# A change to a kernel

A Trainium2 kernel in Tile. Each change is traced through the code before it is run; then its result is given, and at the end why.

## The inputs

From the reference program:

~~~python
kernel_name = 'mk_recurrent_d2_jaxref_r8_4f5700'
~~~

The reference program's inputs, by name, type and shape:

~~~text
L0_attn_x: float32 [16, 256, 128]
L0_attn_Wq: float32 [128, 512]
L0_attn_Wk: float32 [128, 512]
L0_attn_Wv: float32 [128, 128]
L0_attn_Wg: float32 [128, 128]
L0_attn_Wgk1: float32 [128, 16]
L0_attn_Wgk2: float32 [16, 512]
L0_attn_bgk2: float32 [512]
L0_attn_Wo: float32 [128, 128]
L0_attn_gnw: float32 [32]
L0_ffn_Wg: float32 [8, 128]
L0_ffn_W1: float32 [8, 512, 128]
L0_ffn_b1: float32 [8, 512]
L0_ffn_Wo: float32 [128, 256]
L0_ffn_bo: float32 [128]
L1_attn_w_qkv: float32 [128, 384]
L1_attn_w_proj: float32 [128, 128]
L1_ffn_router_w: float32 [16, 128]
L1_ffn_router_bias: float32 [16]
L1_ffn_bank_mag: float32 [16, 128, 256]
L1_ffn_bank_freq: float32 [16, 128, 256]
L1_ffn_bank_phase: float32 [16, 256]
L1_ffn_bank_down: float32 [16, 256, 128]
L1_ffn_norm_w: float32 [128]
~~~

## The kernel

This version passes the check below. Parts that the changes do not touch are left out, as marked.

~~~python
import itertools
import math
from contextlib import ExitStack
import concourse.bass as bass
import concourse.tile as tile
from concourse import mybir
from concourse._compat import with_exitstack
from concourse.masks import make_causal_mask, make_identity, make_lower_triangular, make_upper_triangular
F32 = mybir.dt.float32
I32 = mybir.dt.int32
BF16 = mybir.dt.bfloat16
AF = mybir.ActivationFunctionType
ALU = mybir.AluOpType
AX = mybir.AxisListType
PSUM = bass.MemoryType.PSUM
P = 128
D = 128
SEQ = 256
CH = 64
BT = 512
NTL = BT // P
NSQ = BT // SEQ
GH, DK, DV = 4, 128, 32
LOW = 16
E0, H0 = 8, 256
AH, AD = 16, 8
E1, H1 = 16, 256
CPB = 8
NCH1 = E1 * H1 // P
NT32 = 4096 // P
SLT = (2 * 4096 + E1 * (P - 1)) // P
WROW = 2 * H1 + 2 * D + 2
AHEAD = 12
NEG = -3.0e38
INV2PI = 1.0 / (2.0 * math.pi)
TWOPI = 6.283185
MAGIC = 12582912.0
LN_EXP = "natural_log_exp_and_others"
TRIG = "silu_and_others"
def bc(ap, shape):
    return ap.to_broadcast(shape)
def ib(ap, n):
    s = list(ap.shape)
    return ap.unsqueeze(len(s)).to_broadcast(s + [n])
@with_exitstack
def two_layer_kernel(
    ctx: ExitStack,
    tc: tile.TileContext,
# ... lines 49 to 52 left out
):
    nc = tc.nc
    NT = x.shape[0]
    NB = NT // BT
    cst = ctx.enter_context(tc.tile_pool(name="cst", bufs=1, side="left"))
    xv = x.rearrange("(b t p) d -> b p t d", p=P, t=NTL)
    ov = out.rearrange("(b t p) d -> b p t d", p=P, t=NTL)
    xs = [cst.tile([P, NTL, D], F32, tag=f"x{b}", name=f"x{b}") for b in range(NB)]
    nc.sync.dma_start(xs[0], xv[0])
    c0 = ctx.enter_context(ExitStack())
    keep = c0.enter_context(tc.tile_pool(name="keep", bufs=1, side="right"))
    wp = c0.enter_context(tc.tile_pool(name="wl0", bufs=1, side="right"))
    sb_wq = wp.tile([P, GH * DK], F32, name="sb_wq")
    sb_wk = wp.tile([P, GH * DK], F32, name="sb_wk")
    sb_wvg = wp.tile([P, 2 * D], F32, name="sb_wvg")
    sb_wgk1 = wp.tile([P, LOW], F32, name="sb_wgk1")
    sb_wgk2 = wp.tile([LOW + 1, GH * DK], F32, name="sb_wgk2")
    sb_wo = wp.tile([P, D], F32, name="sb_wo")
    sb_gnw = wp.tile([P, DV], F32, name="sb_gnw")
    sb_wg0 = wp.tile([P, E0], F32, name="sb_wg0")
    sb_w1 = wp.tile([P, E0, 2 * H0], F32, name="sb_w1")
    sb_b1 = wp.tile([P, E0, 4], F32, name="sb_b1")
    sb_wo0 = wp.tile([P, H0 // P, D], F32, name="sb_wo0")
    sb_bo = wp.tile([P, D], F32, name="sb_bo")
    nc.scalar.dma_start(sb_wgk1, wgk1)
    nc.scalar.dma_start(sb_wgk2, wgk2b)
    nc.scalar.dma_start(sb_wvg, wvg)
    nc.scalar.dma_start(sb_wg0, wg0)
    nc.sync.dma_start(sb_wk, wk)
    nc.sync.dma_start(sb_wq, wq)
    nc.scalar.dma_start(sb_wo, wo)
    nc.gpsimd.dma_start(sb_gnw, gnw.partition_broadcast(P))
    for b in range(1, NB):
        nc.sync.dma_start(xs[b], xv[b])
    nc.sync.dma_start(sb_w1[:, 0:4, :], w1[:, 0:4, :])
    nc.sync.dma_start(sb_w1[:, 4:8, :], w1[:, 4:8, :])
    nc.sync.dma_start(sb_b1, b1)
    nc.sync.dma_start(sb_wo0, wo0.rearrange("(c p) d -> p c d", p=P))
    nc.gpsimd.dma_start(sb_bo, bo.partition_broadcast(P))
    ident = cst.tile([P, P], F32, name="ident")
    make_identity(nc, ident)
    upper = cst.tile([P, P], F32, name="upper")
    make_upper_triangular(nc, upper, val=1.0 / 16.0, diag=True)
    nc.gpsimd.memset(upper[0:CH, CH:P], 0.0)
    lower = cst.tile([P, P], F32, name="lower")
    make_lower_triangular(nc, lower, val=1.0 / 16.0, diag=False)
    nc.gpsimd.memset(lower[CH:P, 0:CH], 0.0)
    causal = cst.tile([P, P], F32, name="causal")
    make_causal_mask(nc, causal, mask_val=NEG)
    mhalf = cst.tile([P, 16], F32, name="mhalf")
    nc.gpsimd.memset(mhalf, -0.5)
    rev = cst.tile([P, 16], F32, name="rev")
    nc.gpsimd.iota(rev, pattern=[[-1, 16]], base=16, channel_multiplier=0, allow_small_or_imprecise_dtypes=True)
    hmask = cst.tile([P, 4], F32, name="hmask")
    nc.vector.tensor_reduce(
        hmask, ident.rearrange("p (r j d) -> p j r d", r=4, j=4), AX.XY, ALU.add
    )
    def rsqrt_(pool, out_, var, mul, eps, tag):
        n = out_.free_size()
        t = pool.tile([P, n], F32, tag=tag, name=tag)
        nc.gpsimd.tensor_scalar(t, var, mul, eps, ALU.mult, ALU.add)
        nc.gpsimd.tensor_tensor(out_, t, mhalf[:, :n], ALU.pow)
    def layernorm_T(pool, ps, xb, xnT, xn=None):
        mv = pool.tile([P, NTL, 2], F32, tag="mv", name="mv")
        for t in range(NTL):
            st = pool.tile([P, 6], F32, tag="st", name="st")
            nc.vector.bn_stats(st, xb[:, t, :])
            nc.vector.bn_aggr(mv[:, t, :], st)
        rs = pool.tile([P, NTL], F32, tag="rs", name="rs")
        rsqrt_(pool, rs, mv[:, :, 1], 1.0, 1e-5, "lnv")
        if xn is None:
            xn = pool.tile([P, NTL, D], F32, tag="xn", name="xn")
        pt = ps.tile([P, NTL, P], F32, tag="ps", name="pt")
        for t in range(NTL):
            nc.vector.tensor_scalar(
                xn[:, t, :], xb[:, t, :], mv[:, t, 0:1], rs[:, t : t + 1], ALU.subtract, ALU.mult
            )
            nc.tensor.transpose(pt[:, t, :], xn[:, t, :], ident)
        nc.scalar.copy(xnT, pt.rearrange("p t k -> p (t k)"))
    def top_one(pool, s, ne, oh, m, tag):
        nc.vector.tensor_reduce(m, s, AX.X, ALU.max)
        cand = pool.tile([P, NTL, ne], F32, tag=tag + "c", name=tag + "c")
        nc.vector.tensor_tensor(cand, s, ib(m, ne), ALU.is_equal)
        nc.vector.tensor_tensor(
            cand, cand, bc(rev[:, 16 - ne : 16].unsqueeze(1), [P, NTL, ne]), ALU.mult
        )
        cm = pool.tile([P, NTL], F32, tag=tag + "m", name=tag + "m")
        nc.vector.tensor_reduce(cm, cand, AX.X, ALU.max)
        nc.vector.tensor_tensor(oh, cand, ib(cm, ne), ALU.is_equal)
    def combine_two(pool, comb, oh1, oh2, w1_, w2_, ne, tag):
        tmp = pool.tile([P, NTL, ne], F32, tag=tag, name=tag)
        nc.vector.tensor_tensor(comb, oh1, ib(w1_, ne), ALU.mult)
        nc.vector.tensor_tensor(tmp, oh2, ib(w2_, ne), ALU.mult)
        nc.vector.tensor_tensor(comb, comb, tmp, ALU.add)
    l0 = []
    with ExitStack() as cg:
        big = cg.enter_context(tc.tile_pool(name="gbig", bufs=2, side="right"))
        wk_ = cg.enter_context(tc.tile_pool(name="gwk", bufs=2, side="right"))
        ps = cg.enter_context(tc.tile_pool(name="gps", bufs=6, space=PSUM))
        pa = cg.enter_context(tc.tile_pool(name="gpa", bufs=2, space=PSUM))
        a_bufs = []
        for i in range(2):
            a_sb = big.tile([P, GH, P], F32, tag=f"a{i}", name=f"a{i}", bufs=1)
            nc.gpsimd.memset(a_sb, 0.0)
            a_bufs.append(a_sb)
        nc.scalar.preload_act_table_set(LN_EXP)
        for b in range(NB):
            xnT = keep.tile([P, BT], F32, tag=f"xnT{b}", name=f"xnT{b}")
            s_sb = keep.tile([P, NTL, D], F32, tag=f"s{b}", name=f"s{b}")
            comb = keep.tile([P, NTL, E0], F32, tag=f"comb{b}", name=f"comb{b}")
            l0.append((xnT, s_sb, comb))
            layernorm_T(wk_, ps, xs[b], xnT)
            lowT = wk_.tile([LOW + 1, BT], F32, tag="lowT", name="lowT")
            nc.gpsimd.memset(lowT, 1.0)
            p_low = ps.tile([P, BT], F32, tag="ps", name="p_low")
            nc.tensor.matmul(p_low[:LOW, :], sb_wgk1, xnT, start=True, stop=True)
            nc.scalar.copy(lowT[0:LOW, :], p_low[:LOW, :])
            gk = big.tile([P, NTL, GH * DK], F32, tag="gk", name="gk")
            for t in range(NTL):
                pz = ps.tile([P, BT], F32, tag="ps", name="pz")
                nc.tensor.matmul(pz, lowT[:, t * P : (t + 1) * P], sb_wgk2, start=True, stop=True)
                sp = wk_.tile([P, BT], F32, tag="tmp", name="sp", bufs=4)
                nc.scalar.activation(sp, pz, AF.Abs)
                nc.scalar.activation(sp, sp, AF.Exp, scale=-1.0)
                nc.scalar.activation(sp, sp, AF.Ln, bias=1.0)
                nc.vector.scalar_tensor_tensor(gk[:, t, :], pz, 0.0, sp, ALU.min, ALU.subtract)
            v = wk_.tile([P, NTL, D], F32, tag="v", name="v")
            gt = wk_.tile([P, NTL * GH, DV], F32, tag="gt", name="gt")
            sg = wk_.tile([P, NTL * GH, DV], F32, tag="sg", name="sg")
            gtv = gt.rearrange("p (t h) v -> p t (h v)", t=NTL)
            for u in range(NTL // 2):
                pvg = ps.tile([P, 2, 2 * D], F32, tag="ps", name="pvg")
                for k in range(2):
                    t = 2 * u + k
                    nc.tensor.matmul(pvg[:, k, :], xnT[:, t * P : (t + 1) * P], sb_wvg, start=True, stop=True)
                nc.vector.tensor_copy(v[:, 2 * u : 2 * u + 2, :], pvg[:, :, 0:D])
                nc.scalar.copy(gtv[:, 2 * u : 2 * u + 2, :], pvg[:, :, D : 2 * D])
            nc.scalar.activation(sg, gt, AF.Exp, scale=-1.0)
            nc.vector.tensor_scalar(sg, sg, 1.0, None, ALU.add)
            nc.vector.reciprocal(sg, sg)
            nc.gpsimd.tensor_tensor(sg, sg, gt, ALU.mult)
            nc.gpsimd.tensor_tensor(sg, sg, bc(sb_gnw.unsqueeze(1), [P, NTL * GH, DV]), ALU.mult)
            plg = ps.tile([P, NTL, E0], F32, tag="ps", name="plg")
            for t in range(NTL):
                nc.tensor.matmul(plg[:, t, :], xnT[:, t * P : (t + 1) * P], sb_wg0, start=True, stop=True)
            sc = wk_.tile([P, NTL, E0], F32, tag="sc", name="sc")
            mx = wk_.tile([P, NTL], F32, tag="mx", name="mx")
            nc.vector.tensor_reduce(mx, plg, AX.X, ALU.max)
            nc.vector.tensor_tensor(sc, plg, ib(mx, E0), ALU.subtract)
            nc.scalar.activation(sc, sc, AF.Exp)
            sm = wk_.tile([P, NTL], F32, tag="sm", name="sm")
            nc.vector.tensor_reduce(sm, sc, AX.X, ALU.add)
            nc.vector.reciprocal(sm, sm)
            nc.vector.tensor_tensor(sc, sc, ib(sm, E0), ALU.mult)
            oh1 = wk_.tile([P, NTL, E0], F32, tag="oh1", name="oh1")
            oh2 = wk_.tile([P, NTL, E0], F32, tag="oh2", name="oh2")
            tv1 = wk_.tile([P, NTL], F32, tag="tv1", name="tv1")
            tv2 = wk_.tile([P, NTL], F32, tag="tv2", name="tv2")
# ... lines 211 to 213 left out
            den = wk_.tile([P, NTL], F32, tag="den", name="den")
            nc.vector.tensor_tensor(den, tv1, tv2, ALU.add)
            nc.vector.tensor_scalar(den, den, 1e-9, None, ALU.add)
            nc.vector.reciprocal(den, den)
            nc.vector.tensor_tensor(tv1, tv1, den, ALU.mult)
            nc.vector.tensor_tensor(tv2, tv2, den, ALU.mult)
            combine_two(wk_, comb, oh1, oh2, tv1, tv2, E0, "cmb")
            kg = big.tile([P, NTL, GH * DK], F32, tag="kg", name="kg")
            for t in range(NTL):
                pd = ps.tile([P, GH * DK], F32, tag="ps", name="pd")
                nc.tensor.matmul(pd, lower, gk[:, t, :], start=True, stop=True)
                nc.scalar.activation(kg[:, t, :], pd, AF.Exp)
                pk = ps.tile([P, GH * DK], F32, tag="ps", name="pk")
                nc.tensor.matmul(pk, xnT[:, t * P : (t + 1) * P], sb_wk, start=True, stop=True)
                nc.vector.tensor_tensor(kg[:, t, :], pk, kg[:, t, :], ALU.mult)
            qg = big.tile([P, GH, BT], F32, tag="qg", name="qg")
            ki = big.tile([P, GH, BT], F32, tag="ki", name="ki")
            gl = wk_.tile([P, GH, BT // CH], F32, tag="gl", name="gl")
            for h in range(GH):
                hs = slice(h * DK, (h + 1) * DK)
                pg = ps.tile([P, BT], F32, tag="ps", name="pg")
                for t in range(NTL):
                    nc.tensor.matmul(pg[:, t * P : (t + 1) * P], gk[:, t, hs], upper, start=True, stop=True)
                nc.scalar.activation(qg[:, h, :], pg, AF.Exp)
                nc.scalar.activation(ki[:, h, :], pg, AF.Exp, scale=-1.0)
                nc.vector.tensor_copy(gl[:, h, :], qg[:, h, CH - 1 : BT : CH])
                pq = ps.tile([P, BT], F32, tag="ps", name="pq")
                nc.tensor.matmul(pq, sb_wq[:, hs], xnT, start=True, stop=True)
                nc.vector.scalar_tensor_tensor(qg[:, h, :], pq, DK**-0.5, qg[:, h, :], ALU.mult, ALU.mult)
                pk = ps.tile([P, BT], F32, tag="ps", name="pk2")
                nc.tensor.matmul(pk, sb_wk[:, hs], xnT, start=True, stop=True)
                nc.vector.tensor_tensor(ki[:, h, :], pk, ki[:, h, :], ALU.mult)
            states = [None]
            for c in range(SEQ // CH - 1):
                pds = ps.tile([P, NSQ, GH, DV], F32, tag="ps", name="pds")
                for s in range(NSQ):
                    t = s * (SEQ // P) + c // 2
                    r = slice((c % 2) * CH, (c % 2 + 1) * CH)
                    for h in range(GH):
                        nc.tensor.matmul(
                            pds[:, s, h, :], kg[r, t, h * DK : (h + 1) * DK], v[r, t, h * DV : (h + 1) * DV],
                            start=True, stop=True,
                        )
                st = wk_.tile([P, NSQ, GH, DV], F32, tag=f"S{c}", name=f"S{c}")
                if c == 0:
                    nc.vector.tensor_copy(st, pds)
                else:
                    glv = gl.rearrange("p h (s c) -> p s h c", s=NSQ)[:, :, :, c]
                    nc.vector.tensor_tensor(st, states[-1], ib(glv, DV), ALU.mult)
                    nc.vector.tensor_tensor(st, st, pds, ALU.add)
                states.append(st)
            po = pa.tile([P, NTL, GH, DV], F32, tag="po", name="po")
            for t in range(NTL):
                s, ck = t // (SEQ // P), 2 * (t % (SEQ // P))
                pA = ps.tile([P, GH, P], F32, tag="ps", name="pA")
                for h in range(GH):
                    nc.tensor.matmul(
                        pA[:, h, :], ki[:, h, t * P : (t + 1) * P], qg[:, h, t * P : (t + 1) * P],
                        start=True, stop=True,
                    )
                a_sb = a_bufs[t % 2]
                nc.vector.copy_predicated(a_sb, bc(upper.bitcast(I32).unsqueeze(1), [P, GH, P]), pA)
                for h in range(GH):
                    nc.tensor.matmul(
                        po[:, t, h, :], a_sb[:, h, :], v[:, t, h * DV : (h + 1) * DV],
                        start=True, stop=False, skip_group_check=True,
                    )
                    for k in range(2):
                        st = states[ck + k]
                        if st is None:
                            continue
                        lo = t * P + k * CH
                        nc.tensor.matmul(
                            po[k * CH : (k + 1) * CH, t, h, :], qg[:, h, lo : lo + CH], st[:, s, h, :],
                            start=False, stop=True, skip_group_check=True,
                        )
            sq = wk_.tile([P, NTL * GH, DV], F32, tag="tmp", name="sq", bufs=4)
            pov = po.rearrange("p t h v -> p (t h) v")
            nc.scalar.activation(sq, pov, AF.Square)
            ss = wk_.tile([P, NTL * GH], F32, tag="ss", name="ss")
            nc.vector.tensor_reduce(ss, sq, AX.X, ALU.add)
            rs = wk_.tile([P, NTL * GH], F32, tag="rso", name="rso")
            rsqrt_(wk_, rs, ss, 1.0 / DV, 1e-5, "rsv")
            y = wk_.tile([P, NTL * GH, DV], F32, tag="y", name="y")
            nc.vector.tensor_tensor(y, pov, ib(rs, DV), ALU.mult)
            nc.vector.tensor_tensor(y, y, sg, ALU.mult)
            yf = y.rearrange("p (t h) v -> p t (h v)", t=NTL)
            pt = ps.tile([P, NTL, P], F32, tag="ps", name="pyt")
            for t in range(NTL):
                nc.tensor.transpose(pt[:, t, :], yf[:, t, :], ident)
            yT = wk_.tile([P, NTL, P], F32, tag="yT", name="yT")
            nc.scalar.copy(yT, pt)
            p_s = ps.tile([P, NTL, D], F32, tag="ps", name="p_s")
            for t in range(NTL):
                nc.tensor.matmul(p_s[:, t, :], yT[:, t, :], sb_wo, start=True, stop=True)
            nc.scalar.copy(s_sb, p_s)
    w1p = ctx.enter_context(tc.tile_pool(name="wl1", bufs=1, side="left"))
    sb_wqkv = w1p.tile([P, 3 * D], F32, name="sb_wqkv")
    sb_wproj = w1p.tile([P, D], F32, name="sb_wproj")
    sb_wr = w1p.tile([P, E1], F32, name="sb_wr")
    sb_br = w1p.tile([P, E1], F32, name="sb_br")
    sb_nw = w1p.tile([P, D], F32, name="sb_nw")
# ... lines 316 to 323 left out
    dram = ctx.enter_context(tc.tile_pool(name="dram", bufs=1, space=bass.MemoryType.DRAM))
    xsd = dram.tile([SLT * P, D], F32, name="xsd")
    osd = dram.tile([SLT * P, D], F32, name="osd")
    bank = dram.tile([E1, P, WROW], F32, name="bank")
# ... lines 328 to 333 left out
    zero = w1p.tile([P, D], F32, name="zero")
    nc.gpsimd.memset(zero, 0.0)
    nc.sync.dma_start(xsd.rearrange("(j p) d -> p j d", p=P), bc(zero.unsqueeze(1), [P, SLT, D]))
    with ExitStack() as cf:
        wk_ = cf.enter_context(tc.tile_pool(name="fwk", bufs=2, side="right"))
        ps = cf.enter_context(tc.tile_pool(name="fps", bufs=5, space=PSUM))
        pp = cf.enter_context(tc.tile_pool(name="fpp", bufs=3, space=PSUM))
        EG = 2
        for b in range(NB):
            xnT, s_sb, comb = l0[b]
            csum = wk_.tile([P, NTL], F32, tag="csum", name="csum")
            nc.vector.tensor_reduce(csum, comb, AX.X, ALU.add)
            acc = wk_.tile([P, NTL, D], F32, tag="acc", name="acc")
            for t in range(NTL):
                nc.vector.tensor_scalar(acc[:, t, :], sb_bo, csum[:, t : t + 1], None, ALU.mult)
            for e0 in range(0, E0, EG):
                gts = []
                for e in range(e0, e0 + EG):
                    for c in range(2):
                        pb = ps.tile([P, BT], F32, tag="ps", name="pb")
# ... lines 354 to 356 left out
                        sb = wk_.tile([P, BT], F32, tag="sgb", name="sgb", bufs=4)
                        nc.scalar.activation(sb, pb, AF.Sigmoid, bias=sb_b1[:, e, 2 + c : 3 + c])
                        p_a = ps.tile([P, BT], F32, tag="ps", name="p_a")
                        nc.tensor.matmul(p_a, sb_w1[:, e, c * P : (c + 1) * P], xnT, start=True, stop=True)
                        gT = wk_.tile([P, BT], F32, tag="gT", name="gT", bufs=12)
# ... lines 362 to 365 left out
                for u in range(NTL // 2):
                    pe = pp.tile([P, 2, EG, D], F32, tag="pe", name="pe")
# ... lines 368 to 382 left out
            sl = wk_.tile([P, NTL, D], F32, tag="sl", name="sl")
# ... lines 384 to 388 left out
    scale = 1.0 / math.sqrt(AD)
    rp = ctx.enter_context(tc.tile_pool(name="route", bufs=1))
    wgt = rp.tile([P, 2, NT32], F32, name="wgt")
    dst = [rp.tile([P, NT32], I32, name=f"dst{c}") for c in range(2)]
    emap = rp.tile([1, SLT], I32, name="emap")
    with ExitStack() as c1:
        kp = c1.enter_context(tc.tile_pool(name="l1keep", bufs=1))
        xnTs = [kp.tile([P, BT], F32, name=f"xnT1{b}") for b in range(NB)]
        xns = [kp.tile([P, NTL, D], F32, name=f"xn1{b}") for b in range(NB)]
        s_sbs = xns
        sb_wqk = []
        for name, c0_ in (("q", 0), ("k", D)):
            wa = kp.tile([P, 4, 32], F32, name=f"w{name}a")
            wb = kp.tile([P, 4, 32], F32, name=f"w{name}b")
# ... lines 403 to 409 left out
        mrow = kp.tile([P, 4], F32, name="mrow")
# ... lines 411 to 413 left out
        qmask = kp.tile([P, 4], F32, name="qmask")
        nc.vector.tensor_tensor(qmask[:, 0:3], hmask[:, 0:3], mrow[:, 0:3], ALU.add)
        nc.vector.tensor_tensor(qmask[:, 3:4], hmask[:, 0:1], mrow[:, 3:4], ALU.add)
        identb = kp.tile([P, P], BF16, name="identb")
        nc.vector.tensor_copy(identb, ident)
        ident2 = kp.tile([P, 2, P], F32, name="ident2")
        for i in range(2):
            nc.vector.tensor_copy(ident2[:, i, :], ident)
        mq = kp.tile([P, 4, P], BF16, name="mq")
        nc.vector.tensor_copy(mq, bc(causal.unsqueeze(1), [P, 4, P]))
        causT = kp.tile([P, P], F32, name="causT")
        make_lower_triangular(nc, causT, val=NEG, diag=False)
        mk = kp.tile([P, 4, P], BF16, name="mk")
        nc.vector.tensor_copy(mk, bc(causT.unsqueeze(1), [P, 4, P]))
        negms, vas, vbs = [], [], []
        for i in range(3):
            ng = kp.tile([P, 4, 32], F32, name=f"negm{i}")
            nc.vector.memset(ng, 0.0)
            negms.append(ng)
        for i in range(2):
            va = kp.tile([P, NTL, 4, 32], F32, name=f"va{i}")
            vb = kp.tile([P, NTL, 4, 32], F32, name=f"vb{i}")
# ... lines 436 to 440 left out
        wk_ = cr.enter_context(tc.tile_pool(name="rwk", bufs=2))
        ps = cr.enter_context(tc.tile_pool(name="rps", bufs=4, space=PSUM))
        rt = cr.enter_context(tc.tile_pool(name="rt", bufs=1))
        ups = rt.tile([P, P], F32, name="ups")
        make_upper_triangular(nc, ups, val=1.0, diag=False)
        ones = rt.tile([P, P], F32, name="ones")
        nc.gpsimd.memset(ones, 1.0)
        iot = rt.tile([1, SLT], F32, name="iot")
        nc.gpsimd.iota(iot, pattern=[[1, SLT]], base=0, channel_multiplier=0, allow_small_or_imprecise_dtypes=True)
        oh1 = rt.tile([P, NT32, E1], F32, name="oh1a")
        oh2 = rt.tile([P, NT32, E1], F32, name="oh2a")
        cm = rt.tile([P, NT32 + 1, E1], F32, name="cm")
        nc.vector.memset(cm[:, 0, :], 0.0)
        def route(b):
# ... lines 455 to 457 left out
            plg = ps.tile([P, NTL, E1], F32, tag="ps", name="plg1")
            for t in range(NTL):
                nc.tensor.matmul(plg[:, t, :], xnT[:, t * P : (t + 1) * P], sb_wr, start=True, stop=True)
            sc = wk_.tile([P, NTL, E1], F32, tag="sc", name="sc1")
            nc.vector.tensor_tensor(sc, plg, bc(sb_br.unsqueeze(1), [P, NTL, E1]), ALU.add)
            tv1 = wk_.tile([P, NTL], F32, tag="tv1", name="tv11")
            tv2 = wk_.tile([P, NTL], F32, tag="tv2", name="tv21")
# ... lines 465 to 473 left out
            mask = wk_.tile([P, NTL, E1], F32, tag="mask", name="mask")
# ... lines 475 to 478 left out
        def dispatch():
            pc = ps.tile([P, E1], F32, tag="ps", name="pc")
            nc.tensor.matmul(pc, ones, cm[:, NT32, :], start=True, stop=True)
            nt = wk_.tile([P, E1], F32, tag="nt", name="nt")
            nc.vector.tensor_scalar(nt, pc, 63.5, 1.0 / P, ALU.add, ALU.mult)
            nc.vector.tensor_scalar(nt, nt, MAGIC, MAGIC, ALU.add, ALU.subtract)
            inc = wk_.tile([P, E1], F32, tag="inc", name="inc")
            nc.vector.tensor_tensor_scan(inc, ones[:, :E1], nt, 0.0, ALU.mult, ALU.add)
            base = wk_.tile([P, E1], F32, tag="base", name="base")
            nc.vector.tensor_tensor(base, inc, nt, ALU.subtract)
            nc.vector.tensor_scalar(base, base, float(P), None, ALU.mult)
            msk = wk_.tile([P, NT32, E1], F32, tag="y", name="msk")
            nc.vector.tensor_tensor(msk, oh1, oh2, ALU.add)
            rk = ps.tile([P, NT32, E1], F32, tag="ps", name="rk")
            nc.tensor.matmul(rk, ups, msk, start=True, stop=False)
            nc.tensor.matmul(rk, ones, cm[:, 0:NT32, :], start=False, stop=True)
            slot = wk_.tile([P, NT32, E1], F32, tag="y", name="slot")
            nc.vector.tensor_tensor(slot, rk, bc(base.unsqueeze(1), [P, NT32, E1]), ALU.add)
            for c, oh in enumerate((oh1, oh2)):
                pick = wk_.tile([P, NT32, E1], F32, tag="yT", name="pick")
                nc.vector.tensor_tensor(pick, slot, oh, ALU.mult)
                dsf = wk_.tile([P, NT32], F32, tag="dsf", name="dsf")
                nc.vector.tensor_reduce(dsf, pick, AX.X, ALU.add)
                nc.vector.tensor_copy(dst[c], dsf)
            ge = wk_.tile([1, SLT, E1], F32, tag="km", name="ge")
# ... lines 504 to 506 left out
            em = wk_.tile([1, SLT], F32, tag="em", name="em")
# ... lines 508 to 521 left out
        def attention():
            NQ = NT32
            kept, qms, prs, yxs, ys = {}, {}, {}, {}, {}
            def setup(b):
                xnT = xnTs[b]
                qT, kT = [], []
                for i, (wq_, wk__) in enumerate(((wqA, wkA), (wqB, wkB))):
                    pq = ps.tile([P, BT], F32, tag="ps", name="pq1")
                    nc.tensor.matmul(pq, wq_, xnT, start=True, stop=True)
                    q_ = wk_.tile([P, BT], F32, tag=f"qT{i}", name=f"qT{i}")
                    nc.vector.tensor_copy(q_, pq)
                    pk = ps.tile([P, BT], F32, tag="ps", name="pk1")
                    nc.tensor.matmul(pk, wk__, xnT, start=True, stop=True)
                    k_ = wk_.tile([P, BT], F32, tag=f"kT{i}", name=f"kT{i}")
# ... lines 536 to 538 left out
                km = wk_.tile([P, 3, BT], F32, tag="km", name="km")
                for j in range(3):
                    nc.vector.tensor_scalar(km[:, j, :], kT[0], hmask[:, j : j + 1], None, ALU.mult)
                pv = ps.tile([P, NTL, D], F32, tag="ps", name="pv1")
# ... lines 543 to 552 left out
            def maxima(i):
# ... lines 554 to 558 left out
                for u in range(2 + 2 * qi):
                    S = pS.tile([P, 2, 4, P], F32, tag="S", name="Sq")
# ... lines 561 to 581 left out
            def queries(i):
# ... lines 583 to 585 left out
                pq = ps.tile([P, 2, P], F32, tag="ps", name="pqm")
# ... lines 587 to 589 left out
                qm = wk_.tile([P, 4, P], F32, tag="qm", name="qm")
# ... lines 591 to 595 left out
            def probabilities(i):
# ... lines 597 to 600 left out
                for kt in range(qi + 1):
                    pr = wk_.tile([P, 4, 4, P], F32, tag="pr", name="pr", bufs=3)
# ... lines 603 to 605 left out
                    for u in range(2):
                        S = pS.tile([P, 2, 4, P], F32, tag="S", name="Sk")
# ... lines 608 to 619 left out
            def weighted(i):
# ... lines 621 to 623 left out
                yx = pp.tile([P, 4, P], F32, tag="yx", name="yx")
# ... lines 625 to 633 left out
                yt = wk_.tile([P, 4, P], F32, tag="yt", name="yt")
                nc.vector.tensor_copy(yt, yx)
                yxs[i] = yt
            def normed(i):
                b, t = i // NTL, i % NTL
                yt = yxs.pop(i)
                pt = ps.tile([P, 4, P], F32, tag="ps", name="pyt1")
# ... lines 641 to 643 left out
                rec = wk_.tile([P, 4, 4], F32, tag="rec", name="rec")
                nc.vector.reciprocal(rec[:, 0:3, :], pt4[:, 0:3, :, 24])
                nc.vector.reciprocal(rec[:, 3, :], pt4[:, 3, :, 0])
                if t == 0:
                    ys[b] = wk_.tile([P, NTL, 4, 4, AD], F32, tag="y", name="y1", bufs=1)
# ... lines 649 to 653 left out
                if t == NTL - 1:
                    yf = ys.pop(b).rearrange("p t j s d -> p t (j s d)")
                    pt = ps.tile([P, NTL, P], F32, tag="ps", name="pyT1")
                    for t_ in range(NTL):
                        nc.tensor.transpose(pt[:, t_, :], yf[:, t_, :], ident)
                    yT = wk_.tile([P, NTL, P], F32, tag="yT", name="yT1", bufs=1)
                    nc.scalar.copy(yT, pt)
                    p_s = ps.tile([P, NTL, D], F32, tag="ps", name="p_s1")
# ... lines 662 to 679 left out
        def experts(tiles, regs, other, steps):
            nc.scalar.preload_act_table_set(LN_EXP)
            xg = hp.tile([P, len(tiles), D], F32, tag="xg", name="xg")
            j0 = tiles[0]
            got = nc.sync.dma_start(xg, xsd[j0 * P : (j0 + len(tiles)) * P, :].rearrange("(j p) d -> p j d", p=P))
            for put in puts:
                tc.add_manual_dep(
# ... lines 687 to 691 left out
            for i0 in range(0, len(tiles), 4):
                n4 = min(4, len(tiles) - i0)
                pt = pf_.tile([P, 4, P], F32, tag="pf", name="pxt")
                for i in range(n4):
                    nc.tensor.transpose(pt[:, i, :], xg[:, i0 + i, :], ident)
                xgT = hp.tile([P, 4, P], F32, tag="xgT", name="xgT", bufs=3)
                nc.scalar.copy(xgT[:, 0:n4, :], pt[:, 0:n4, :])
                xgTs.append(xgT)
            for i, j in enumerate(tiles):
                wt = hp.tile([P, WROW], F32, tag="wt", name="wt", bufs=CPB + 2)
# ... lines 702 to 706 left out
            for i0 in range(0, len(tiles), 2):
                n2 = min(2, len(tiles) - i0)
                pf = pf_.tile([P, 4, P], F32, tag="pf", name="pf")
# ... lines 710 to 714 left out
                z = hp.tile([P, 4, P], F32, tag="z", name="z", bufs=2)
# ... lines 716 to 720 left out
                v = hp.tile([P, 4, P], F32, tag="v", name="vt", bufs=CPB // 2 + 1)
# ... lines 722 to 732 left out
            for i0 in range(0, len(tiles), 2):
                n = 2 * min(2, len(tiles) - i0)
                pm = pf_.tile([P, 4, P], F32, tag="pf", name="pm")
# ... lines 736 to 741 left out
                th = hp.tile([P, 4, P], F32, tag="th", name="th", bufs=CPB // 2 + 1)
# ... lines 743 to 749 left out
            og = hp.tile([P, len(tiles), D], F32, tag="og", name="og", bufs=1)
            for i0 in range(0, len(tiles), 4):
                n4 = min(4, len(tiles) - i0)
                pe = pf_.tile([P, 4, D], F32, tag="pf", name="pe1")
# ... lines 754 to 762 left out
        def finish(b):
            gg = hp.tile([P, 2, NTL, D], F32, tag="xg", name="gg")
# ... lines 765 to 774 left out
            acc = wk_.tile([P, NTL, D], F32, tag="qT0", name="acc1")
            nc.vector.tensor_tensor(acc, gg[:, 0], gg[:, 1], ALU.add)
            sq = wk_.tile([P, NTL, D], F32, tag="kT0", name="sq1")
            nc.vector.tensor_tensor(sq, acc, acc, ALU.mult)
            ss = wk_.tile([P, NTL], F32, tag="ss", name="ss1")
            nc.vector.tensor_reduce(ss, sq, AX.X, ALU.add)
            rs = wk_.tile([P, NTL], F32, tag="rso", name="rso1")
# ... lines 782 to 790 left out
        with tc.manual_schedule(engines={mybir.EngineType.Activation}):
# ... lines 792 to 796 left out
            wk_ = c1.enter_context(tc.tile_pool(name="l1wk", bufs=2))
            hp = c1.enter_context(tc.tile_pool(name="l1h", bufs=2))
            pS = c1.enter_context(tc.tile_pool(name="l1pS", bufs=2, space=PSUM))
            ps = c1.enter_context(tc.tile_pool(name="l1ps", bufs=1, space=PSUM))
            pp = c1.enter_context(tc.tile_pool(name="l1pp", bufs=1, space=PSUM))
            pf_ = c1.enter_context(tc.tile_pool(name="l1pf", bufs=2, space=PSUM))
# ... lines 803 to 818 left out
_OUT = ((16, 256, 128), "float32")
def _laid_out(i):
    import numpy as np
    a = {k: np.asarray(v) for k, v in i.items()}
# ... lines 823 to 847 left out
def kernel(**inputs):
# ... lines 849 to 852 left out
    for name, a in _laid_out(inputs).items():
        arrays[f"in_{name}_dram"] = a
        args.append(
            nc.dram_tensor(f"in_{name}_dram", a.shape, mybir.dt.from_np(a.dtype), kind="ExternalInput").ap()
        )
    o = nc.dram_tensor("out_0_dram", (16 * 256, D), F32, kind="ExternalOutput").ap()
# ... lines 859 to 863 left out
~~~

## The check

Each version is built for the chip and then run in the instruction-level simulator with its race detector on. The run must end, and the outputs must be finite and agree with the reference within bounds. A version can fail by a data race, a semaphore race, a deadlock, NaN or inf, wrong values, a read of memory that it has not written, or a refusal by the build. The simulator fills memory that was never written with NaN and refuses most reads of bytes that still belong to an earlier tile. Tile gives a tile its slot at its first write; tiles of one tag take their slots in the order in which the code first writes them, while other ready work may be reordered; a deadlock over slots is found when the kernel is built.

## Change 1, to the kernel above

~~~diff
--- before.py
+++ after.py
@@ -65,23 +65,27 @@
     sb_wq = wp.tile([P, GH * DK], F32, name="sb_wq")
     sb_wk = wp.tile([P, GH * DK], F32, name="sb_wk")
     sb_wvg = wp.tile([P, 2 * D], F32, name="sb_wvg")
-    sb_wgk1 = wp.tile([P, LOW], F32, name="sb_wgk1")
-    sb_wgk2 = wp.tile([LOW + 1, GH * DK], F32, name="sb_wgk2")
+    sb_wgk1 = wp.tile([P, GH * 32], F32, name="sb_wgk1")
+    sb_wgk2 = wp.tile([P, DK], F32, name="sb_wgk2")
     sb_wo = wp.tile([P, D], F32, name="sb_wo")
-    sb_gnw = wp.tile([P, DV], F32, name="sb_gnw")
+    sb_gnw = wp.tile([P, 1], F32, name="sb_gnw")
     sb_wg0 = wp.tile([P, E0], F32, name="sb_wg0")
     sb_w1 = wp.tile([P, E0, 2 * H0], F32, name="sb_w1")
     sb_b1 = wp.tile([P, E0, 4], F32, name="sb_b1")
     sb_wo0 = wp.tile([P, H0 // P, D], F32, name="sb_wo0")
     sb_bo = wp.tile([P, D], F32, name="sb_bo")
-    nc.scalar.dma_start(sb_wgk1, wgk1)
-    nc.scalar.dma_start(sb_wgk2, wgk2b)
+    nc.vector.memset(sb_wgk1, 0.0)
+    nc.vector.memset(sb_wgk2, 0.0)
+    for h in range(GH):
+        nc.scalar.dma_start(sb_wgk1[:, 32 * h : 32 * h + LOW], wgk1)
+        nc.scalar.dma_start(sb_wgk2[32 * h : 32 * h + LOW + 1, :], wgk2b[:, h * DK : (h + 1) * DK])
     nc.scalar.dma_start(sb_wvg, wvg)
     nc.scalar.dma_start(sb_wg0, wg0)
     nc.sync.dma_start(sb_wk, wk)
     nc.sync.dma_start(sb_wq, wq)
     nc.scalar.dma_start(sb_wo, wo)
-    nc.gpsimd.dma_start(sb_gnw, gnw.partition_broadcast(P))
+    for h in range(GH):
+        nc.scalar.dma_start(sb_gnw[h * DV : (h + 1) * DV, :], gnw.unsqueeze(1))
     for b in range(1, NB):
         nc.sync.dma_start(xs[b], xv[b])
     nc.sync.dma_start(sb_w1[:, 0:4, :], w1[:, 0:4, :])
@@ -92,11 +96,7 @@
     ident = cst.tile([P, P], F32, name="ident")
     make_identity(nc, ident)
     upper = cst.tile([P, P], F32, name="upper")
-    make_upper_triangular(nc, upper, val=1.0 / 16.0, diag=True)
-    nc.gpsimd.memset(upper[0:CH, CH:P], 0.0)
-    lower = cst.tile([P, P], F32, name="lower")
-    make_lower_triangular(nc, lower, val=1.0 / 16.0, diag=False)
-    nc.gpsimd.memset(lower[CH:P, 0:CH], 0.0)
+    make_upper_triangular(nc, upper, val=1.0, diag=True)
     causal = cst.tile([P, P], F32, name="causal")
     make_causal_mask(nc, causal, mask_val=NEG)
     mhalf = cst.tile([P, 16], F32, name="mhalf")
@@ -107,6 +107,18 @@
     nc.vector.tensor_reduce(
         hmask, ident.rearrange("p (r j d) -> p j r d", r=4, j=4), AX.XY, ALU.add
     )
+    one16 = cst.tile([P, 1], F32, name="one16")
+    nc.vector.tensor_reduce(one16, ident.rearrange("p (s r) -> p r s", s=4)[:, LOW : LOW + 1, :], AX.X, ALU.add)
+    eps5 = cst.tile([P, 1], F32, name="eps5")
+    nc.gpsimd.memset(eps5, 1e-5)
+    rmask = wp.tile([P, 2 * BT], F32, name="rmask")
+    nc.gpsimd.memset(rmask, 1.0)
+    nc.gpsimd.memset(rmask[:, 0 : 2 * BT : CH], 0.0)
+    blk = wp.tile([P, P], F32, name="blk")
+    nc.gpsimd.memset(blk, 0.0)
+    for h in range(GH):
+        nc.gpsimd.memset(blk[h * DV : (h + 1) * DV, h * DV : (h + 1) * DV], 1.0 / DV)
+    nc.vector.tensor_scalar(sb_wo, sb_wo, sb_gnw, None, ALU.mult)
     def rsqrt_(pool, out_, var, mul, eps, tag):
         n = out_.free_size()
         t = pool.tile([P, n], F32, tag=tag, name=tag)
@@ -148,50 +160,102 @@
     with ExitStack() as cg:
         big = cg.enter_context(tc.tile_pool(name="gbig", bufs=2, side="right"))
         wk_ = cg.enter_context(tc.tile_pool(name="gwk", bufs=2, side="right"))
-        ps = cg.enter_context(tc.tile_pool(name="gps", bufs=6, space=PSUM))
-        pa = cg.enter_context(tc.tile_pool(name="gpa", bufs=2, space=PSUM))
+        p2 = cg.enter_context(tc.tile_pool(name="gp2", bufs=2, space=PSUM))
+        ps = cg.enter_context(tc.tile_pool(name="gps", bufs=3, space=PSUM))
+        pa = cg.enter_context(tc.tile_pool(name="gpa", bufs=1, space=PSUM))
         a_bufs = []
-        for i in range(2):
+        for i in range(4):
             a_sb = big.tile([P, GH, P], F32, tag=f"a{i}", name=f"a{i}", bufs=1)
             nc.gpsimd.memset(a_sb, 0.0)
             a_bufs.append(a_sb)
         nc.scalar.preload_act_table_set(LN_EXP)
-        for b in range(NB):
+        held = {}
+        def decays(b):
             xnT = keep.tile([P, BT], F32, tag=f"xnT{b}", name=f"xnT{b}")
             s_sb = keep.tile([P, NTL, D], F32, tag=f"s{b}", name=f"s{b}")
             comb = keep.tile([P, NTL, E0], F32, tag=f"comb{b}", name=f"comb{b}")
             l0.append((xnT, s_sb, comb))
             layernorm_T(wk_, ps, xs[b], xnT)
-            lowT = wk_.tile([LOW + 1, BT], F32, tag="lowT", name="lowT")
-            nc.gpsimd.memset(lowT, 1.0)
+            yield
             p_low = ps.tile([P, BT], F32, tag="ps", name="p_low")
-            nc.tensor.matmul(p_low[:LOW, :], sb_wgk1, xnT, start=True, stop=True)
-            nc.scalar.copy(lowT[0:LOW, :], p_low[:LOW, :])
-            gk = big.tile([P, NTL, GH * DK], F32, tag="gk", name="gk")
-            for t in range(NTL):
-                pz = ps.tile([P, BT], F32, tag="ps", name="pz")
-                nc.tensor.matmul(pz, lowT[:, t * P : (t + 1) * P], sb_wgk2, start=True, stop=True)
-                sp = wk_.tile([P, BT], F32, tag="tmp", name="sp", bufs=4)
+            nc.tensor.matmul(p_low, sb_wgk1, xnT, start=True, stop=True)
+            lowT = wk_.tile([P, BT], F32, tag="lowT", name="lowT")
+            nc.scalar.activation(lowT, p_low, AF.Identity, bias=one16)
+            eg = big.tile([P, GH, BT], F32, tag="eg", name="eg")
+            eis = []
+            for u in range(GH // 2):
+                hs = slice(2 * u, 2 * u + 2)
+                pz = p2.tile([P, 2, BT], F32, tag="p2", name="pz")
+                for c in range(2):
+                    r = slice(32 * (2 * u + c), 32 * (2 * u + c) + 32)
+                    nc.tensor.matmul(pz[:, c], sb_wgk2[r, :], lowT[r, :], start=True, stop=True)
+                sp = wk_.tile([P, 2, BT], F32, tag="sp", name="sp")
                 nc.scalar.activation(sp, pz, AF.Abs)
                 nc.scalar.activation(sp, sp, AF.Exp, scale=-1.0)
                 nc.scalar.activation(sp, sp, AF.Ln, bias=1.0)
-                nc.vector.scalar_tensor_tensor(gk[:, t, :], pz, 0.0, sp, ALU.min, ALU.subtract)
+                nc.vector.scalar_tensor_tensor(sp, pz, 0.0, sp, ALU.min, ALU.subtract)
+                cum = wk_.tile([P, 2, BT], F32, tag="cum", name="cum", bufs=1)
+                nc.vector.tensor_tensor_scan(
+                    cum.rearrange("p h i -> p (h i)"), rmask, sp.rearrange("p h i -> p (h i)"), 0.0,
+                    ALU.mult, ALU.add,
+                )
+                nc.scalar.activation(eg[:, hs], cum, AF.Exp, scale=1.0 / 16.0)
+                ei = wk_.tile([P, 2, BT], F32, tag="ei", name="ei")
+                eis.append(ei)
+                nc.scalar.activation(ei, cum, AF.Exp, scale=-1.0 / 16.0)
+                yield
+            qg = big.tile([P, GH, NTL, 3, CH], F32, tag="qg", name="qg")
+            qgf = qg.rearrange("p h t c i -> p (h t) (c i)")
+            kk = big.tile([P, GH, NTL, 3, CH], F32, tag="kk", name="kk")
+            kkf = kk.rearrange("p h t c i -> p (h t) c i")
+            for u in range(GH // 2):
+                hs = slice(2 * u, 2 * u + 2)
+                hts = slice(2 * u * NTL, (2 * u + 2) * NTL)
+                pq = p2.tile([P, 2, BT], F32, tag="p2", name="pq")
+                for c in range(2):
+                    h = 2 * u + c
+                    nc.tensor.matmul(pq[:, c], sb_wq[:, h * DK : (h + 1) * DK], xnT, start=True, stop=True)
+                nc.vector.scalar_tensor_tensor(
+                    qgf[:, hts, 0 : 2 * CH], pq.rearrange("p h (t i) -> p (h t) i", t=NTL), DK**-0.5,
+                    eg[:, hs].rearrange("p h (t i) -> p (h t) i", t=NTL), ALU.mult, ALU.mult,
+                )
+                pk = p2.tile([P, 2, BT], F32, tag="p2", name="pk")
+                for c in range(2):
+                    h = 2 * u + c
+                    nc.tensor.matmul(pk[:, c], sb_wk[:, h * DK : (h + 1) * DK], xnT, start=True, stop=True)
+                nc.vector.tensor_tensor(
+                    kkf[:, hts, 0::2, :], pk.rearrange("p h (t c i) -> p (h t) c i", t=NTL, c=2),
+                    eis[u].rearrange("p h (t c i) -> p (h t) c i", t=NTL, c=2), ALU.mult,
+                )
+                yield
+            ge = eg.rearrange("p h (t c i) -> p h t c i", t=NTL, c=2)
+            nc.vector.tensor_tensor(
+                kkf[:, :, 1, :], kkf[:, :, 0, :], ib(ge.rearrange("p h t c i -> p (h t) c i")[:, :, 0, CH - 1], CH),
+                ALU.mult,
+            )
+            nc.vector.tensor_tensor(
+                qg[:, :, 1::2, 2, :], qg[:, :, 1::2, 1, :], ib(ge[:, :, 1::2, 0, CH - 1], CH), ALU.mult
+            )
+            kg = big.tile([P, GH, NSQ, P], F32, tag="kg", name="kg")
+            nc.vector.tensor_tensor(
+                kg, kk[:, :, 0::2, 1:3, :].rearrange("p h s c i -> p h s (c i)"),
+                ib(ge[:, :, 0::2, 1, CH - 1], P), ALU.mult,
+            )
+            yield
             v = wk_.tile([P, NTL, D], F32, tag="v", name="v")
-            gt = wk_.tile([P, NTL * GH, DV], F32, tag="gt", name="gt")
-            sg = wk_.tile([P, NTL * GH, DV], F32, tag="sg", name="sg")
-            gtv = gt.rearrange("p (t h) v -> p t (h v)", t=NTL)
-            for u in range(NTL // 2):
-                pvg = ps.tile([P, 2, 2 * D], F32, tag="ps", name="pvg")
-                for k in range(2):
-                    t = 2 * u + k
-                    nc.tensor.matmul(pvg[:, k, :], xnT[:, t * P : (t + 1) * P], sb_wvg, start=True, stop=True)
-                nc.vector.tensor_copy(v[:, 2 * u : 2 * u + 2, :], pvg[:, :, 0:D])
-                nc.scalar.copy(gtv[:, 2 * u : 2 * u + 2, :], pvg[:, :, D : 2 * D])
-            nc.scalar.activation(sg, gt, AF.Exp, scale=-1.0)
-            nc.vector.tensor_scalar(sg, sg, 1.0, None, ALU.add)
-            nc.vector.reciprocal(sg, sg)
-            nc.gpsimd.tensor_tensor(sg, sg, gt, ALU.mult)
-            nc.gpsimd.tensor_tensor(sg, sg, bc(sb_gnw.unsqueeze(1), [P, NTL * GH, DV]), ALU.mult)
+            pv = ps.tile([P, NTL, D], F32, tag="ps", name="pv")
+            for t in range(NTL):
+                nc.tensor.matmul(pv[:, t, :], xnT[:, t * P : (t + 1) * P], sb_wvg[:, 0:D], start=True, stop=True)
+            nc.scalar.copy(v, pv)
+            pg = ps.tile([P, BT], F32, tag="ps", name="pg")
+            nc.tensor.matmul(pg, sb_wvg[:, D : 2 * D], xnT, start=True, stop=True)
+            sg = wk_.tile([P, BT], F32, tag="sg", name="sg")
+            nc.scalar.activation(sg, pg, AF.Exp, scale=-1.0)
+            nc.scalar.activation(sg, sg, AF.Ln, bias=1.0)
+            nc.scalar.activation(sg, sg, AF.Exp, scale=-1.0)
+            nc.vector.tensor_tensor(sg, pg, sg, ALU.mult)
+            held[b] = (qg, kk, kg, v, sg, s_sb)
+            yield
             plg = ps.tile([P, NTL, E0], F32, tag="ps", name="plg")
             for t in range(NTL):
                 nc.tensor.matmul(plg[:, t, :], xnT[:, t * P : (t + 1) * P], sb_wg0, start=True, stop=True)
@@ -218,95 +282,61 @@
             nc.vector.tensor_tensor(tv1, tv1, den, ALU.mult)
             nc.vector.tensor_tensor(tv2, tv2, den, ALU.mult)
             combine_two(wk_, comb, oh1, oh2, tv1, tv2, E0, "cmb")
-            kg = big.tile([P, NTL, GH * DK], F32, tag="kg", name="kg")
-            for t in range(NTL):
-                pd = ps.tile([P, GH * DK], F32, tag="ps", name="pd")
-                nc.tensor.matmul(pd, lower, gk[:, t, :], start=True, stop=True)
-                nc.scalar.activation(kg[:, t, :], pd, AF.Exp)
-                pk = ps.tile([P, GH * DK], F32, tag="ps", name="pk")
-                nc.tensor.matmul(pk, xnT[:, t * P : (t + 1) * P], sb_wk, start=True, stop=True)
-                nc.vector.tensor_tensor(kg[:, t, :], pk, kg[:, t, :], ALU.mult)
-            qg = big.tile([P, GH, BT], F32, tag="qg", name="qg")
-            ki = big.tile([P, GH, BT], F32, tag="ki", name="ki")
-            gl = wk_.tile([P, GH, BT // CH], F32, tag="gl", name="gl")
-            for h in range(GH):
-                hs = slice(h * DK, (h + 1) * DK)
-                pg = ps.tile([P, BT], F32, tag="ps", name="pg")
-                for t in range(NTL):
-                    nc.tensor.matmul(pg[:, t * P : (t + 1) * P], gk[:, t, hs], upper, start=True, stop=True)
-                nc.scalar.activation(qg[:, h, :], pg, AF.Exp)
-                nc.scalar.activation(ki[:, h, :], pg, AF.Exp, scale=-1.0)
-                nc.vector.tensor_copy(gl[:, h, :], qg[:, h, CH - 1 : BT : CH])
-                pq = ps.tile([P, BT], F32, tag="ps", name="pq")
-                nc.tensor.matmul(pq, sb_wq[:, hs], xnT, start=True, stop=True)
-                nc.vector.scalar_tensor_tensor(qg[:, h, :], pq, DK**-0.5, qg[:, h, :], ALU.mult, ALU.mult)
-                pk = ps.tile([P, BT], F32, tag="ps", name="pk2")
-                nc.tensor.matmul(pk, sb_wk[:, hs], xnT, start=True, stop=True)
-                nc.vector.tensor_tensor(ki[:, h, :], pk, ki[:, h, :], ALU.mult)
-            states = [None]
-            for c in range(SEQ // CH - 1):
-                pds = ps.tile([P, NSQ, GH, DV], F32, tag="ps", name="pds")
-                for s in range(NSQ):
-                    t = s * (SEQ // P) + c // 2
-                    r = slice((c % 2) * CH, (c % 2 + 1) * CH)
+            yield
+        def mixed(b):
+            qg, kk, kg, v, sg, s_sb = held.pop(b)
+            po = pa.tile([P, BT], F32, tag="po", name="po")
+            for s in range(NSQ):
+                for t in (2 * s, 2 * s + 1):
+                    pA = ps.tile([P, GH, P], F32, tag="ps", name="pA")
                     for h in range(GH):
+                        nc.tensor.matmul(pA[0:CH, h, 0:CH], kk[:, h, t, 0, :], qg[:, h, t, 0, :], start=True, stop=True)
                         nc.tensor.matmul(
-                            pds[:, s, h, :], kg[r, t, h * DK : (h + 1) * DK], v[r, t, h * DV : (h + 1) * DV],
+                            pA[:, h, CH:P], kk[:, h, t, 1:3, :].rearrange("p c i -> p (c i)"), qg[:, h, t, 1, :],
                             start=True, stop=True,
                         )
-                st = wk_.tile([P, NSQ, GH, DV], F32, tag=f"S{c}", name=f"S{c}")
-                if c == 0:
-                    nc.vector.tensor_copy(st, pds)
-                else:
-                    glv = gl.rearrange("p h (s c) -> p s h c", s=NSQ)[:, :, :, c]
-                    nc.vector.tensor_tensor(st, states[-1], ib(glv, DV), ALU.mult)
-                    nc.vector.tensor_tensor(st, st, pds, ALU.add)
-                states.append(st)
-            po = pa.tile([P, NTL, GH, DV], F32, tag="po", name="po")
-            for t in range(NTL):
-                s, ck = t // (SEQ // P), 2 * (t % (SEQ // P))
-                pA = ps.tile([P, GH, P], F32, tag="ps", name="pA")
+                    nc.vector.copy_predicated(a_bufs[t], bc(upper.bitcast(I32).unsqueeze(1), [P, GH, P]), pA)
+                pf = ps.tile([P, GH, P], F32, tag="ps", name="pf0")
                 for h in range(GH):
-                    nc.tensor.matmul(
-                        pA[:, h, :], ki[:, h, t * P : (t + 1) * P], qg[:, h, t * P : (t + 1) * P],
-                        start=True, stop=True,
-                    )
-                a_sb = a_bufs[t % 2]
-                nc.vector.copy_predicated(a_sb, bc(upper.bitcast(I32).unsqueeze(1), [P, GH, P]), pA)
-                for h in range(GH):
-                    nc.tensor.matmul(
-                        po[:, t, h, :], a_sb[:, h, :], v[:, t, h * DV : (h + 1) * DV],
-                        start=True, stop=False, skip_group_check=True,
-                    )
-                    for k in range(2):
-                        st = states[ck + k]
-                        if st is None:
-                            continue
-                        lo = t * P + k * CH
+                    nc.tensor.matmul(pf[:, h, :], kg[:, h, s, :], qg[:, h, 2 * s + 1, 0::2, :], start=True, stop=True)
+                a_off = wk_.tile([P, GH, P], F32, tag="aoff", name="aoff")
+                nc.scalar.copy(a_off, pf)
+                for t in (2 * s, 2 * s + 1):
+                    for h in range(GH):
+                        r = slice(h * DV, (h + 1) * DV)
                         nc.tensor.matmul(
-                            po[k * CH : (k + 1) * CH, t, h, :], qg[:, h, lo : lo + CH], st[:, s, h, :],
-                            start=False, stop=True, skip_group_check=True,
+                            po[r, t * P : (t + 1) * P], v[:, t, r], a_bufs[t][:, h, :],
+                            start=True, stop=(t % 2 == 0), skip_group_check=True,
                         )
-            sq = wk_.tile([P, NTL * GH, DV], F32, tag="tmp", name="sq", bufs=4)
-            pov = po.rearrange("p t h v -> p (t h) v")
-            nc.scalar.activation(sq, pov, AF.Square)
-            ss = wk_.tile([P, NTL * GH], F32, tag="ss", name="ss")
-            nc.vector.tensor_reduce(ss, sq, AX.X, ALU.add)
-            rs = wk_.tile([P, NTL * GH], F32, tag="rso", name="rso")
-            rsqrt_(wk_, rs, ss, 1.0 / DV, 1e-5, "rsv")
-            y = wk_.tile([P, NTL * GH, DV], F32, tag="y", name="y")
-            nc.vector.tensor_tensor(y, pov, ib(rs, DV), ALU.mult)
-            nc.vector.tensor_tensor(y, y, sg, ALU.mult)
-            yf = y.rearrange("p (t h) v -> p t (h v)", t=NTL)
-            pt = ps.tile([P, NTL, P], F32, tag="ps", name="pyt")
-            for t in range(NTL):
-                nc.tensor.transpose(pt[:, t, :], yf[:, t, :], ident)
-            yT = wk_.tile([P, NTL, P], F32, tag="yT", name="yT")
-            nc.scalar.copy(yT, pt)
+                    if t % 2:
+                        for h in range(GH):
+                            r = slice(h * DV, (h + 1) * DV)
+                            nc.tensor.matmul(
+                                po[r, t * P : (t + 1) * P], v[:, t - 1, r], a_off[:, h, :],
+                                start=False, stop=True, skip_group_check=True,
+                            )
+                yield
+            sq = wk_.tile([P, BT], F32, tag="sq", name="sq")
+            nc.scalar.activation(sq, po, AF.Square)
+            pss = ps.tile([P, BT], F32, tag="ps", name="pss")
+            nc.tensor.matmul(pss, blk, sq, start=True, stop=True)
+            nc.scalar.activation(sq, pss, AF.Ln, bias=eps5)
+            nc.scalar.activation(sq, sq, AF.Exp, scale=-0.5)
+            yT = wk_.tile([P, BT], F32, tag="sq", name="yT")
+            nc.vector.tensor_tensor(yT, po, sq, ALU.mult)
+            nc.vector.tensor_tensor(yT, yT, sg, ALU.mult)
+            yield
             p_s = ps.tile([P, NTL, D], F32, tag="ps", name="p_s")
             for t in range(NTL):
-                nc.tensor.matmul(p_s[:, t, :], yT[:, t, :], sb_wo, start=True, stop=True)
+                nc.tensor.matmul(p_s[:, t, :], yT[:, t * P : (t + 1) * P], sb_wo, start=True, stop=True)
             nc.scalar.copy(s_sb, p_s)
+        for b in range(NB + 1):
+            both = [decays(b)] if b < NB else []
+            both += [mixed(b - 1)] if b else []
+            while both:
+                for g in list(both):
+                    if next(g, both) is both:
+                        both.remove(g)
     w1p = ctx.enter_context(tc.tile_pool(name="wl1", bufs=1, side="left"))
     sb_wqkv = w1p.tile([P, 3 * D], F32, name="sb_wqkv")
     sb_wproj = w1p.tile([P, D], F32, name="sb_wproj")
~~~

### Trace

1. The diff, in its order.
   - `sb_wgk1` becomes [P, 128], `sb_wgk2` [P, 128] and `sb_gnw` [P, 1]. Two vector memsets and per-head DMAs fill them.
   - `upper` becomes plain 1.0, and `lower` goes.
   - `one16`, `eps5`, `rmask` and `blk` are new, and `sb_wo` is scaled in place.
   - PSUM pools become `gp2` (2 tiles of two banks), `gps` (3) and `gpa` (1). `a_bufs` grows to four.
   - The batch loop becomes the generators `decays` and `mixed`, with `held` between them. New tags are `eg`, `sp`, `cum`, `ei`, `qg`, `kk`, `kg`, `aoff` and `sq`.
   - The states and their matmuls go. Scores `pA` are written in two matmuls per head, and cross-tile scores go through `pf`.
   - A driver interleaves `decays(b)` with `mixed(b-1)`.

2. Gate weights. Do the zero rows and the bias row line up? Head h takes columns 32h..32h+15 of `sb_wgk1`, so `p_low` rows 32h..32h+15 hold the low projection and rows 32h+16..32h+31 are zero. `one16` sums `ident` columns 16, 48, 80 and 112, so it is 1 where p % 32 is 16. `AF.Identity, bias=one16` makes row 32h+16 one, which meets row 17 of `wgk2b`. The memsets write the rest of both weights before the DMAs land, in overlapping bytes that Tile orders. Closed.

3. Are the row tiles legal? `sb_wgk2[r, :]` and `lowT[r, :]` start at 0, 32, 64 and 96, the allowed starts. For u=0, c=0 and 1 write `pz[:, 0]` and `pz[:, 1]`, 2 KiB each, thus different banks. The different-row-tile collision needs one bank, so none arises.

4. PSUM count: 2×2 + 3 + 1 = 8 banks. It fits exactly.

5. SBUF in bytes per partition, right and left together, with NB = 4096/512 = 8.
   - `cst`: 16384 + 3×512 + small = 18144.
   - `keep`: 8×(2048+2048+128) = 33792.
   - `wl0`: 29376, of which `rmask` 4096 and `sb_w1` 16384.
   - `gbig`: four `a` 8192, `eg` 16384, `qg` 24576, `kk` 24576, `kg` 8192 = 81920.
   - `gwk`: `xn` 4096, `lowT` 4096, `sp` 8192, `cum` 4096, `ei` 8192, `v` 4096, `sg` 4096, `aoff` 4096, `sq` 4096 = 45056, and small tiles near 1900 (lines 211 to 213 are left out).
   - The sum is about 210200. The Trainium skill's SBUF page gives roughly 208 KiB usable on this chip. About 2600 remain, so no refusal follows from the printed tiles.

6. The scan: is the decay reset right? `rmask[:, 0 : 2 * BT : CH]` is zero at 0, 64, ..., 960, and 1 elsewhere. At 64 the state is multiplied by 0 and `sp` added, so each chunk restarts, and at 512 the second head restarts too. The factor 1/16 moved from `upper` into the `Exp` scales. The values match.

7. Chunk slots. `kkf[:, hts, 0::2, :]` fills slots 0 and 2. Slot 1 is slot 0 times the end decay of chunk 0. `qg` slots 0 and 1 come from `qgf[:, hts, 0 : 2 * CH]`; slot 2 is written only for t = 1 and 3. The reads are slots 0 and 1 for all t, and `0::2` (0 and 2) at t = 2s+1. Every read slot has a writer. `kg` takes slots 1 and 2 at t = 0 and 2, times the end decay of chunk 1, which carries keys to the start of the odd tile. The algebra holds.

8. Generator order. With b=0 `decays(0)` runs alone and sets `held[0]`; with b=1 both run; with b=8 only `mixed(7)` runs. Does a `ps` tile live across a yield while three others are claimed? `pt`, `p_low`, `pv`, `pg`, `plg`, `pA`, `pf`, `pss` and `p_s` are each consumed before the next yield of their generator, and at most two are needed together. `ei` has two slots and two tiles per batch. `qg`, `kk`, `kg`, `v` and `sg` have two slots, one for `mixed(b-1)` and one for `decays(b)`. `sq` alternates with `yT`. No cycle of slots shows.

9. `po` accumulation. For t=0, four heads write quadrants 0..3, columns 0..127, with `start=True`. For t=1 each head's start clears its quadrant's bits, then sets those of columns 128..255. The `start=False` matmuls add `a_off` onto those columns only. Columns 0..127 are not added to again, so cleared bits cost nothing. Closed.

10. The `pA` tile: who writes all of it? For each h:
    - `nc.tensor.matmul(pA[0:CH, h, 0:CH], kk[:, h, t, 0, :], qg[:, h, t, 0, :], ...)` writes partitions 0..63, columns 0..63;
    - the second matmul writes `pA[:, h, CH:P]`, partitions 0..127, columns 64..127.

    Partitions 64..127, columns 0..63 of each of the four heads have no writer. The next instruction is `nc.vector.copy_predicated(a_bufs[t], bc(upper.bitcast(I32).unsqueeze(1), [P, GH, P]), pA)`, whose source is the whole of `pA`. Does the mask remove the read? For p ≥ 64 and i < 64, p > i, so `upper` is 0 and the destination keeps its zero. Values are therefore right, and a NaN there would not be stored. The operand still covers those bytes, however.

11. What do those bytes hold? `pA` takes a `ps` slot of three, already used in `decays` by `pt`, `p_low`, `pv`, `pg` and `plg`, most of them full 2 KiB writes. Does `start=True` touch the missing block? The Trainium skill's PSUM page says that clearing changes bits and not data, and covers the quadrants written; the first matmul has M = 64 and reaches quadrants 0 and 1 only. The second reaches all quadrants, yet sets bits only at its columns 64..127. So partitions 64..127, columns 0..63 still belong to an earlier tile when Vector reads `pA`. The stated check refuses such a read, with no exemption stated for predicated-off elements. In the replaced code each `pA[:, h, :]` was written over 128×128, so this gap is new. It is met at the first t of `mixed(0)`.

12. The remaining places. `pss` through `blk` gives the mean over 32 values, and `Ln` then `Exp` with -0.5 gives the inverse root. `sg` as `pg` times exp(-ln(1+exp(-g))) is silu. `sb_wo` takes `sb_gnw` per row h·32+v, as the norm weight did. Each Vector op here has at most one PSUM input. GpSimd touches no PSUM in the new lines. No further fault shows.

13. Weighing. The numbers should agree, and space and slots fit, tightly. The one place that meets a stated rule is the full read of the partly written `pA`; it occurs on every schedule. The doubt is whether a masked-off source element counts as read. The forecast is a refused stale read at the first `copy_predicated` in `mixed(0)`.

Verdict before the run: it reads memory that it has not written, or goes out of bounds (chance of passing: 36 in 100).

### Result

The version read memory that it had not written, or went out of bounds.

~~~text
RuntimeError: Attempt to read data for psum tensor pA_348 (id: 14) accessed memory that's potentially conflicting with
  - pg_266 (line 250, id: 10)
~~~

## Trying a fix

Steps 10 and 11 found this fault: `pA_348` is the `pA` read whole by `copy_predicated`, and `pg_266` the earlier `ps` tile still owning the unwritten block. The repair reads only written parts, which keeps the split matmuls; other printed PSUM reads are fully covered.

~~~diff
--- before.py
+++ after.py
@@ -296,5 +296,14 @@
                             start=True, stop=True,
                         )
-                    nc.vector.copy_predicated(a_bufs[t], bc(upper.bitcast(I32).unsqueeze(1), [P, GH, P]), pA)
+                    nc.vector.copy_predicated(
+                        a_bufs[t][0:CH, :, 0:CH],
+                        bc(upper.bitcast(I32).unsqueeze(1)[0:CH, :, 0:CH], [CH, GH, CH]),
+                        pA[0:CH, :, 0:CH],
+                    )
+                    nc.vector.copy_predicated(
+                        a_bufs[t][:, :, CH:P],
+                        bc(upper.bitcast(I32).unsqueeze(1)[:, :, CH:P], [P, GH, CH]),
+                        pA[:, :, CH:P],
+                    )
                 pf = ps.tile([P, GH, P], F32, tag="ps", name="pf0")
                 for h in range(GH):
~~~

The two copies read exactly the regions that the two matmuls per head write. The skipped block of `a_bufs[t]` keeps its zero from the initial memset, as the mask already required. No tile or byte is added. The risks are the sliced broadcast mask and a later fault in the new layer-0 code that the stop hid; the algebra and slots recount correctly, so passing is likely. Chance of passing: 84 in 100.

The patched version passed the check.

The run confirms that two reads matching the written regions satisfy the check, with the split matmuls kept; it was not run on a chip. The patch only quiets the check: the mask already kept the unwritten block out of `a_bufs[t]`, so both versions store the same values there. The patch gives up one whole-tile copy for two Vector instructions per tile. "Other printed PSUM reads are fully covered" goes too far: the writers of `yx`, read by `nc.vector.tensor_copy(yt, yx)`, are in left-out lines 625 to 633. The printed code shows no other place to mend.

## Why change 1 failed

The deciding rule, that most reads may not touch bytes that still belong to an earlier tile, is in the stated check and the message, which shows that the mask does not exempt the source.

Before change 1 the same `copy_predicated` was protected by score matmuls that wrote every `pA[:, h, :]` over 128×128.

On a chip the mask `upper` is 0 in that block, so the stale values would be discarded by the code's own mask: only the checker objects (not run).

The trace in hindsight. The forecast was right. One detail of step 1 is false: the tags `qg` and `kg` are not new, since the replaced code already had both with other shapes; the forecast does not rest on it. The SBUF sum recounts to 208288 bytes plus about 1900 of small tiles, under about 208 KiB, and PSUM to 4 + 3 + 1 = 8 banks. The result settles the doubt of step 13: a masked-off source element counts as read. Since the program reached the simulator, the build refused neither the space of step 5 nor the slot order of step 8. Step 5 rested partly on left-out lines 211 to 213 and an estimate for small tiles. No second fault was named, and the pass of the patched version, which touches only the `copy_predicated` call, bears out the values argued in steps 2, 6, 7, 9 and 12 within the check's bounds.

To carry over. When a change splits a full PSUM write into partial matmuls, check that their union, with any other write to the tile, covers every element of each later operand, the source of a `copy_predicated` included, since this checker counts masked-off source bytes as read.
